# A change to a kernel

A Trainium2 kernel in raw Bass. Each change is traced through the code before it is run; then its result is given, and at the end why.

## The inputs

From the reference program:

~~~python
kernel_name = 'mk_adaln_attn_ffn_d1_seqx_r8_a2a8ef'
~~~

The reference program's inputs, by name, type and shape:

~~~text
x: float32 [64, 32, 512]
itok_B_0_15: int32 [64]
itok_B_2_6: int32 [64]
L0_cond_weights: float32 [16, 32, 32]
L0_attn_qkv_w: float32 [12288, 512]
L0_attn_out_w: float32 [512, 4096]
L0_attn_gate_w: float32 [4096, 512]
L0_attn_norm_w: float32 [4096]
L0_cond2_W_gate: float32 [1376, 512]
L0_cond2_W_up: float32 [1376, 512]
L0_cond2_W_down: float32 [512, 1376]
L0_cond2_A_gate: float32 [1, 16, 16, 512]
L0_cond2_B_gate: float32 [1, 16, 1376, 16]
L0_cond2_A_up: float32 [1, 16, 16, 512]
L0_cond2_B_up: float32 [1, 16, 1376, 16]
L0_cond2_A_down: float32 [1, 16, 16, 1376]
L0_cond2_B_down: float32 [1, 16, 512, 16]
L0_ffn_weight_real: float32 [512, 512]
L0_ffn_bias: float32 [512]
~~~

## The kernel

This version passes the check below. Parts that the changes do not touch are left out, as marked.

~~~python
from contextlib import ExitStack
import numpy as np
import concourse.bass as bass
from concourse import mybir
F32 = mybir.dt.float32
F32R = mybir.dt.float32r
I32 = mybir.dt.int32
U32 = mybir.dt.uint32
ALU = mybir.AluOpType
ACT = mybir.ActivationFunctionType
P = 128
BATCH, SEQ, HID = 64, 32, 512
TOK = BATCH * SEQ
KH = HID // P
NT = 512
NC = TOK // NT
TILES = TOK // P
TPC = NT // P
BPC = NT // SEQ
HEADS, D = 32, 128
CONDS, RANK = 16, 16
RK = CONDS * RANK // P
F = 1376
FC = -(-F // P)
EPS = 1e-5
HD = HEADS * D
UNITS = HEADS * NC
FUNITS = FC * NC
Q, K, G, O = range(4)
FOUT = KH + RK
GB = P // RANK
GT = GB * SEQ
NG = TOK // GT
GPC = NT // GT
LAST = UNITS - NC
FW_AT = [0, 512, 1024, 1536, 1792]
# ... lines 37 to 42 stand in the diff
        def sem(name):
            return ctx.enter_context(nc.semaphore(name))
        def sb(name, shape, dt=F32, scope=ctx):
            return scope.enter_context(nc.sbuf_tensor(name, shape, dt))
# ... lines 47 to 53 stand in the diff
        sq_acc = sb("sq_acc", [P, TOK])
        const = sb("const", [P, 4 + GB])
        cidx = sb("cidx", [P, TILES], I32)
        lidx = sb("lidx", [P, BATCH], I32)
        lidxf = sb("lidxf", [P, BATCH])
        lmask = sb("lmask", [P, RK, BATCH])
        ridx = sb("ridx", [P, NG], I32)
        fidx = sb("fidx", [P, 2, NG], U32)
        fstep = sb("fstep", [P, NG], U32)
        aidx = sb("aidx", [P, NG], U32)
        ones = sb("ones", [P, P])
        ident = sb("ident", [P, P])
        bias_sb = sb("bias_sb", [P, KH])
        alpha = sb("alpha", [P, KH])
        att = ExitStack()
        v_hi = sb("v_hi", [P, KH, 2 * D], F32R, att)
        v_lo = sb("v_lo", [P, KH, 2 * D], F32R, att)
        raw_v = sb("raw_v", [P, KH, 2 * D], F32, att)
        raw = sb("raw", [P, 4, HID], F32, att)
        w_hi, w_lo = [None, None], [None, None]
# ... lines 74 to 80 stand in the diff
        qt = sb("qt", [P, NT], F32, att)
        kt = sb("kt", [P, NT], F32, att)
# ... lines 83 to 95 stand in the diff
        agt = td[:, 1, :].rearrange("p (b n) -> p b n", b=2)
        bdw = sb("bdw", [P, RK, HID])
# ... lines 98 to 115 stand in the diff
        ld_w = [sem(f"ld_w{p}") for p in range(4)]
        ld_v = sem("ld_v")
        ld_m = [sem(f"ld_m{p}") for p in range(2)]
        idx_done, mixw_zero, mixw_done = sem("idx_done"), sem("mixw_zero"), sem("mixw_done")
        mix_done, mix_hi, mix_lo = sem("mix_done"), sem("mix_hi"), sem("mix_lo")
        acc_zero = sem("acc_zero")
# ... lines 122 to 124 left out
        q_sil, k_sil, v_sil, g_tanh, sq_done = sem("q_sil"), sem("k_sil"), sem("v_sil"), sem("g_tanh"), sem("sq_done")
        s_masked, t1_done, goh_done, go_done = sem("s_masked"), sem("t1_done"), sem("goh_done"), sem("go_done")
        sq_added, out_acc = sem("sq_added"), sem("out_acc")
        ld_xt = [sem(f"ld_xt{c}") for c in range(NC)]
        ld_ag = [sem(f"ld_ag{n}") for n in range(2)]
        lidxf_done, lmask_done, ridx_done = sem("lidxf_done"), sem("lmask_done"), sem("ridx_done")
        fidx_done, fidx_seen, at_done, at_copied = sem("fidx_done"), sem("fidx_seen"), sem("at_done"), sem("at_copied")
        ss_done, ms_done, rec_done, rstd_done = sem("ss_done"), sem("ms_done"), sem("rec_done"), sem("rstd_done")
        nrm_done, x1_done, x1_hi, x1_lo = sem("nrm_done"), sem("x1_done"), sem("x1_hi"), sem("x1_lo")
# ... lines 134 to 136 left out
        fh_done, fl_done = sem("fh_done"), sem("fl_done")
        fg_done, fu_done, fo_done = sem("fg_done"), sem("fu_done"), sem("fo_done")
        fg_sil, fact_done, fah_done, fal_done, f_acc = sem("fg_sil"), sem("fact_done"), sem("fah_done"), sem("fal_done"), sem("f_acc")
        ld_bd, ld_lt = sem("ld_bd"), sem("ld_lt")
        sgn_done, abs_done, asum_done, alpha_done = sem("sgn_done"), sem("abs_done"), sem("asum_done"), sem("alpha_done")
# ... lines 142 to 151 stand in the diff
            pe.matmul(dst, w_h, x_l, start=False, stop=False)
            return pe.matmul(dst, w_l, x_h, start=False, stop=last)
        block = ctx.enter_context(nc.Block())
        @block.sync
        def _(sp):
            sp.dma_start(cidx[:, :], cond_idx).then_inc(ld_small, 16)
            sp.dma_start(const[:, :], consts).then_inc(ld_small, 16)
            def load_x(c):
# ... lines 160 to 169 stand in the diff
            sp.dma_start(ridx[:, :], rank_idx).then_inc(ld_late, 16)
            sp.dma_start(bias_sb[:, :], bias).then_inc(ld_late, 16)
            sp.dma_start(ident[:, :], eye).then_inc(ld_late, 16)
            def load_head(n):
                for p in range(4):
                    sp.wait_ge(wl_done, 4 * n + p - 3)
# ... lines 176 to 178 left out
            with sp.Fori(1, HEADS // 2) as m:
                sp.wait_ge(vl_done, 2 * m)
                sp.dma_start(raw_v[:, :, :], v_w[bass.ds(m, 1)].rearrange("a p k n -> p (a k) n")
                             ).then_inc(ld_v, 16)
                load_head(2 * m)
# ... lines 184 to 190 stand in the diff
                             ).then_inc(ld_f[p], 16)
            sp.dma_start(bdw[:, :, :], bdown_w).then_inc(ld_bd, 16)
            sp.dma_start(lin_tt[:, :, :], lin_t).then_inc(ld_lt, 16)
            with sp.Fori(1, FC) as f:
                for p in range(4):
                    sp.wait_ge(fl_done, 4 * f + p - 3)
# ... lines 197 to 199 left out
            for n in range(NC * KH):
                c, o = n // KH, n % KH
                sp.wait_ge(res_done, n + 1)
                sp.dma_start(out[o, :, ck(c)], res[:, n % 4, :]).then_inc(stored[n % 4], 16)
            for r in range(4):
                sp.wait_ge(stored[r], 16 * NC * KH // 4)
        @block.gpsimd
# ... lines 207 to 213 stand in the diff
            pool.memset(sq_acc[:, :], 0.0).then_inc(acc_zero, 1)
            def load_misc(n, par):
                pool.dma_start(mb[:, par, :], misc[bass.ds(n, 1)].rearrange("a p n -> p (a n)")
                               ).then_inc(ld_m[par], 16)
# ... lines 218 to 224 stand in the diff
                    load_misc(2 * m + par, par)
            def gather_a(g):
                if g >= 2:
                    pool.wait_ge(at_done, g - 1)
                pool.indirect_dma_start(ag[:, g % 2, :], None, a_w,
                                        bass.IndirectOffsetOnAxis(ap=aidx[:, g:g + 1], axis=0)
                                        ).then_inc(ld_ag[g % 2], 16)
            def gather_fb(par):
                for g in range(NG):
                    pool.indirect_dma_start(fb[par][:, g, :], None, b_w,
                                            bass.IndirectOffsetOnAxis(ap=fidx[:, par, g:g + 1], axis=0)
                                            ).then_inc(ld_fb[par], 16)
            def split_x1(c):
                pool.wait_ge(x1_hi, c + 1)
                pool.tensor_tensor(hx_lo[:, :, ck(c)], acc[:, :, ck(c)], hx_hi[:, :, ck(c)].bitcast(F32),
                                   ALU.subtract).then_inc(x1_lo, 1)
            pool.wait_ge(ridx_done, 3)
            pool.wait_ge(out_acc, 4 * LAST)
            pool.memset(fstep[:, :], 2 * CONDS * RANK).then_inc(fidx_done, 1)
            gather_a(0)
# ... lines 245 to 262 stand in the diff
                                   ).then_inc(fidx_done, 1)
                pool.wait_ge(fidx_done, 2 * m + par)
                pool.sem_inc(fidx_seen, 1)
                gather_fb(par)
            pool.wait_ge(fidx_done, 1)
            with pool.Fori(1, FC // 2) as m:
                next_fb(m, 0)
                next_fb(m, 1)
# ... lines 271 to 287 stand in the diff
                               hx_hi[:, k, ck(c)], hx_lo[:, k, ck(c)], k == 0, k == KH - 1)
                mm.then_inc(done, 1)
            def project_v(c, half):
                for t in range(2 * half, 2 * half + 2):
                    at = col(c * TPC + t)
                    for k in range(KH):
                        mm = three(pe, bank_v[:, col(t % 2, 2 * D)], hx_hi[:, k, at], hx_lo[:, k, at],
                                   v_hi[:, k, :], v_lo[:, k, :], k == 0, k == KH - 1)
                mm.then_inc(v_done, 1)
            def attend(u, v, par, c):
# ... lines 298 to 301 left out
                for t in range(TPC):
                    mm = pe.matmul(bank_o[:, col(t)], vt[:, c * TPC + t, col(par)], sm[:, col(t)],
                                   start=True, stop=True)
                mm.then_inc(o_done, 1)
            def project_out(u, par, n):
                g = 4 * u + n
                if n == 0:
                    pe.wait_ge(go_done, u + 1)
                if not isinstance(g, int) or g > 1:
                    pe.wait_ge(out_acc, g - 1)
                three(pe, bank_out[n % 2][:, :], w_hi[par][:, O, col(n)], w_lo[par][:, O, col(n)],
                      go_hi[:, :], go_lo[:, :], True, True).then_inc(out_done, 1)
            def unit(i, j):
# ... lines 315 to 345 left out
                wait(pe, s_masked, u)
                for t in range(TPC):
                    mm = pe.matmul(bank_s[:, col(t)], kt[:, col(t)], qt[:, col(t)], start=True, stop=True)
                mm.then_inc(s_done, 1)
# ... lines 350 to 357 stand in the diff
                    unit(i, j)
            def sum_squares(c):
                pe.wait_ge(sq_added, LAST + c + 1)
                wait(pe, ms_done, c)
                pe.matmul(bank_v[:, :], ones[:, :], sq_acc[:, ck(c)], start=True, stop=True
                          ).then_inc(ss_done, 1)
            pe.wait_ge(ones_set, 1)
            for j in range(2, 8):
                unit(HEADS // 2 - 1, j)
# ... lines 367 to 375 stand in the diff
                for m in range(2):
                    for k in range(KH):
                        mm = pe.transpose(banks[m][:, col(k)], ag[:, g % 2, col(KH * m + k)], ident[:, :])
                mm.then_inc(at_done, 1)
# ... lines 380 to 388 stand in the diff
                pe.wait_ge(x1_done, g // GPC + 1)
                if g >= 2:
# ... lines 391 to 403 stand in the diff
                                   lt[:, part, col(GPC * c + g, GT)], start=False, stop=(g == GPC - 1))
                mm.then_inc(done, 1)
            def funit(i, j, front=True):
                u, c, par, f = 8 * i + j, j % 4, j // 4 % 2, 2 * i + j // 4
                bpar, bf = (j - 1) // 4 % 2, 2 * i + (j - 1) // 4
                def downs(ns):
                    for n in ns:
                        g = FOUT * (u - 1) + n
                        if n == 0:
                            pe.wait_ge(fal_done, u)
                            if (j - 1) % 4 == 0:
                                pe.wait_ge(fl_done, 4 * bf + 4)
# ... lines 416 to 425 stand in the diff
                    wait(pe, fg_sil, u)
                    up_or_gate(par, 0, c, bank_q, fg_done)
                if j > 0:
                    downs(range(3))
                if front:
                    if c == 0:
                        pe.wait_ge(fl_done, 4 * f + 2)
                    wait(pe, fact_done, u)
                    up_or_gate(par, 1, c, bank_k, fu_done)
# ... lines 435 to 458 stand in the diff
                    n = KH * c + o
                    if n >= 4:
                        pe.wait_ge(res_act, n - 3)
                    for k in range(KH):
                        pe.matmul(banks[4 + n % 4][:, :], sgn[:, k, col(o)], y_hi[:, c % 2, k, :],
                                  start=(k == 0), stop=False)
# ... lines 465 to 484 stand in the diff
            def head_hi(n, p, par):
                act.wait_ge(ld_w[p], 16 * n + 16)
                act.activation(w_hi[par][:, p, :], raw[:, p, :], ACT.Copy).then_inc(wh_done, 1)
            def v_hi_half(m, half):
                if half == 0:
# ... lines 490 to 504 stand in the diff
                               bank_v[:, :].rearrange("p (t n) -> p t n", t=2), ACT.Silu).then_inc(v_sil, 1)
            def square(u):
# ... lines 507 to 513 stand in the diff
                act.wait_ge(q_done, u + 1)
                act.activation(qt[:, :], bank_q[:, :], ACT.Silu).then_inc(q_sil, 1)
                if j > 0:
                    square(u - 1)
                if ahead:
# ... lines 519 to 524 stand in the diff
                act.activation(kt[:, :], bank_k[:, :], ACT.Silu).then_inc(k_sil, 1)
# ... lines 526 to 532 stand in the diff
                    unit(i, j)
            def root(c):
                act.wait_ge(rec_done, c + 1)
                act.activation(sq_acc[:, ck(c)], sq_acc[:, ck(c)], ACT.Sqrt).then_inc(rstd_done, 1)
            def x1_his(c):
                act.wait_ge(x1_done, c + 1)
                act.activation(hx_hi[:, :, ck(c)], acc[:, :, ck(c)], ACT.Copy).then_inc(x1_hi, 1)
            def copy_at(g):
                act.wait_ge(at_done, g + 1)
                if g >= 2:
                    act.wait_ge(rank_done, g - 1)
# ... lines 544 to 569 stand in the diff
                wait(act, fact_done, u)
                act.activation(sg, bank_q[:, :], ACT.Silu).then_inc(fg_sil, 1)
                if ahead:
                    ffn_hi(f + 1, c, 1 - par)
                act.wait_ge(fact_done, u + 1)
                act.activation(fa_hi[:, :], ft, ACT.Copy).then_inc(fah_done, 1)
            for p in range(4):
                ffn_hi(0, p, 0)
            funit(0, 0)
            funit(0, 1)
            with act.Fori(0, FC // 2 - 1) as i:
                for j in range(2, 10):
# ... lines 582 to 593 stand in the diff
                    act.wait_ge(y_done, n + 1)
                    if c >= 2 and o == 0:
                        act.wait_ge(lin_done, KH * (c - 1))
                    act.activation(y_hi[:, c % 2, o, :], acc[:, o, ck(c)], ACT.Copy).then_inc(yh_done, 1)
            y_his(0)
            for c in range(NC):
# ... lines 600 to 611 left out
        def _(dve):
# ... lines 613 to 615 left out
            dve.memset(mixw[:, :, :], 0.0).then_inc(mixw_zero, 1)
            def head_lo(n, p, par):
                dve.wait_ge(wh_done, 4 * n + p + 1)
                dve.tensor_tensor(w_lo[par][:, p, :], raw[:, p, :], w_hi[par][:, p, :].bitcast(F32),
                                  ALU.subtract).then_inc(wl_done, 1)
            def v_lo_half(m, half):
                dve.wait_ge(vh_done, 2 * m + half + 1)
# ... lines 623 to 657 stand in the diff
                                  bank_s[:, :].rearrange("p (t n) -> p t n", t=TPC),
                                  mb[:, par, 0:P].unsqueeze(1).to_broadcast([P, TPC, P]),
                                  ALU.mult).then_inc(s_masked, 1)
            def gate_o(u, par, c):
                dve.wait_ge(g_tanh, u + 1)
                dve.wait_ge(sq_done, u + 1)
                dve.scalar_tensor_tensor(out=t1[:, :], in0=tg[:, :], scalar=1.0, in1=bank_o[:, :],
                                         op0=ALU.add, op1=ALU.mult).then_inc(t1_done, 1)
# ... lines 666 to 669 left out
                dve.scalar_tensor_tensor(out=go_lo[:, :], in0=t1[:, :], scalar=mb[:, par, P:P + 1],
                                         in1=go_hi[:, :].bitcast(F32), op0=ALU.mult, op1=ALU.subtract
                                         ).then_inc(go_done, 1)
                dve.tensor_tensor(sq_acc[:, ck(c)], sq_acc[:, ck(c)], sq[:, :], ALU.add
                                  ).then_inc(sq_added, 1)
            def add_out(u, c, n):
# ... lines 676 to 686 stand in the diff
                        v_lo_half(m + 1, c)
                if j > 0:
                    add_out(u - 1, bc, 0)
                    add_out(u - 1, bc, 1)
                if c == 0:
                    dve.wait_ge(ld_m[par], 16 * (i + j // 8) + 16)
                mask_s(u, par)
# ... lines 694 to 702 stand in the diff
            def mean(c):
                at = sq_acc[:, ck(c)]
                dve.wait_ge(ss_done, c + 1)
                dve.tensor_scalar(at, bank_v[:, :], 4.0 / HD, EPS, ALU.mult, ALU.add).then_inc(ms_done, 1)
                dve.wait_ge(ms_done, c + 1)
                dve.reciprocal(at, at).then_inc(rec_done, 1)
            def norm(c):
                at = acc[:, :, ck(c)]
                dve.wait_ge(rstd_done, c + 1)
                dve.tensor_tensor(at, at, sq_acc[:, ck(c)].unsqueeze(1).to_broadcast([P, KH, NT]),
# ... lines 713 to 745 stand in the diff
                dve.wait_ge(fo_done, FOUT * u + n + 1)
                dst = acc[:, n, ck(c)] if n < KH else td[:, n - KH, ck(c)]
                dve.tensor_tensor(dst, dst, bank_f[(FOUT * j + n) % 4][:, :], ALU.add).then_inc(f_acc, 1)
            def funit(i, j, front=True, ahead=True):
                u, c, par, f = 8 * i + j, j % 4, j // 4 % 2, 2 * i + j // 4
                if j > 0:
                    for n in range(3):
                        add_down(u - 1, j - 1, n)
                if ahead:
                    ffn_lo(f + 1, c, 1 - par)
                if j > 0:
                    for n in range(3, FOUT):
                        add_down(u - 1, j - 1, n)
                if front:
                    dve.wait_ge(fu_done, u + 1)
                    dve.wait_ge(fg_sil, u + 1)
                    dve.tensor_tensor(ft, sg, bank_k[:, :], ALU.mult).then_inc(fact_done, 1)
                    dve.wait_ge(fah_done, u + 1)
                    dve.tensor_tensor(fa_lo[:, :], ft, fa_hi[:, :].bitcast(F32), ALU.subtract
                                      ).then_inc(fal_done, 1)
            for p in range(4):
                ffn_lo(0, p, 0)
            funit(0, 0)
            dve.wait_ge(facc_zero, 1 + NC)
            funit(0, 1)
# ... lines 771 to 801 stand in the diff
                for o in range(KH):
# ... lines 803 to 805 left out
                    dve.tensor_tensor(r, r, hx_hi[:, o, ck(c)].bitcast(F32), ALU.add).then_inc(res_a, 1)
                    dve.wait_ge(res_a, n + 1)
                    dve.tensor_tensor(r, r, hx_lo[:, o, ck(c)].bitcast(F32), ALU.add).then_inc(res_done, 1)
# ... lines 809 to 819 left out
def kernel(**inputs):
# ... lines 821 to 825 left out
    def chunked(w):
        return np.asarray(w).reshape(-1, KH, P).transpose(2, 1, 0)
# ... lines 828 to 835 left out
    norm = np.asarray(inputs["L0_attn_norm_w"]).reshape(HEADS, D, 1)
# ... lines 837 to 851 left out
    a_w = np.concatenate([np.asarray(inputs[n])[0].reshape(CONDS * RANK, HID)
                          for n in ("L0_cond2_A_gate", "L0_cond2_A_up")], 1)
    bdown = np.asarray(inputs["L0_cond2_B_down"])[0].transpose(0, 2, 1).reshape(RK, P, HID).transpose(1, 0, 2)
    lin = np.asarray(inputs["L0_ffn_weight_real"])
    rows = np.arange(P)
    consts = np.stack([rows % SEQ, rows // RANK, rows // RANK + P // RANK, rows % RANK]
# ... lines 858 to 864 stand in the diff
        consts=consts, eye=np.eye(P, dtype=np.float32),
        cond_w=np.asarray(inputs["L0_cond_weights"]).reshape(CONDS * SEQ, SEQ),
        head_w=head_w, v_w=v_w, misc=misc, a_w=a_w, ffn_w=ffn_w, b_w=b_w, bdown_w=bdown,
        lin_t=chunked(lin),
        bias=np.asarray(inputs["L0_ffn_bias"]).reshape(KH, P).T,
# ... lines 870 to 879 left out
~~~

## The check

Each version is built for the chip and then run in the instruction-level simulator with its race detector on. The run must end, and the outputs must be finite and agree with the reference within bounds. A version can fail by a data race, a semaphore race, a deadlock, NaN or inf, wrong values, a read of memory that it has not written, or a refusal by the build. The simulator fills memory that was never written with NaN and refuses most reads of bytes that still belong to an earlier tile.

## Change 1, to the kernel above

~~~diff
--- before.py
+++ after.py
@@ -37,6 +37,10 @@
 def wait(eng, sem, value):
     if not isinstance(value, int) or value > 0:
         eng.wait_ge(sem, value)
+def ck(c):
+    return slice(c * NT, (c + 1) * NT)
+def col(n, w=P):
+    return slice(n * w, (n + 1) * w)
 def build(nc, x_tok, x_t, cond_idx, lora_idx, rank_idx, consts, eye, cond_w, head_w, v_w, misc, a_w,
           ffn_w, b_w, bdown_w, lin_t, bias, out):
     with ExitStack() as ctx:
@@ -47,7 +51,9 @@
         banks = [ctx.enter_context(nc.psum_tensor(f"bank{n}", [P, NT], F32)) for n in range(8)]
         bank_q, bank_k, bank_g, bank_v, bank_s, bank_o, bank_x0, bank_x1 = banks
         bank_out = [bank_x0, bank_x1]
+        bank_rank = [bank_s, bank_g]
         bank_f = [bank_s, bank_o, bank_x0, bank_x1]
+        bank_bd = [bank_g, bank_v]
         acc = sb("acc", [P, KH, TOK])
         hx_hi = sb("hx_hi", [P, KH, TOK], F32R)
         hx_lo = sb("hx_lo", [P, KH, TOK], F32R)
@@ -74,7 +80,8 @@
         w_hi[0] = sb("w_hi0", [P, 4, HID], F32R, att)
         w_lo[0] = sb("w_lo0", [P, 4, HID], F32R, att)
         mixw = sb("mixw", [P, TILES, P], F32, att)
-        gath = sb("gath", [P, TILES, 2 * SEQ], F32, att)
+        gath = sb("gath", [P, TILES, SEQ], F32, att)
+        sm = sb("sm", [P, NT], F32, att)
         w_hi[1] = sb("w_hi1", [P, 4, HID], F32R, att)
         w_lo[1] = sb("w_lo1", [P, 4, HID], F32R, att)
         mb = sb("mb", [P, 2, P + 1], F32, att)
@@ -83,13 +90,13 @@
         vt = sb("vt", [P, TILES, 2 * D], F32, att)
         tg = sb("tg", [P, NT], F32, att)
         sq = sb("sq", [P, NT], F32, att)
-        sm = sb("sm", [P, NT], F32, att)
         t1 = sb("t1", [P, NT], F32, att)
         go_hi = sb("go_hi", [P, NT], F32R, att)
         go_lo = sb("go_lo", [P, NT], F32R, att)
         gidx = sb("gidx", [P, TILES], U32, att)
         att.close()
         lt = sb("lt", [P, 4, TOK])
+        x_c = [lt[:, c, :].rearrange("p (k n) -> p k n", k=KH) for c in range(NC)]
         fb = [lt[:, 2 + par, :].rearrange("p (g n) -> p g n", g=NG) for par in range(2)]
         td = sb("td", [P, RK, TOK])
         ag = td[:, 0, :].rearrange("p (b n) -> p b n", b=2)
@@ -98,18 +105,20 @@
         lin_tt = sb("lin_tt", [P, KH, HID])
         ffn = ExitStack()
         fraw = sb("fraw", [P, FW_AT[-1]], F32, ffn)
-        fw_hi = sb("fw_hi", [P, 2, FW_AT[-1]], F32R, ffn)
-        fw_lo = sb("fw_lo", [P, 2, FW_AT[-1]], F32R, ffn)
         fa_hi = sb("fa_hi", [P, NT], F32R, ffn)
         fa_lo = sb("fa_lo", [P, NT], F32R, ffn)
+        fw_hi, fw_lo = [], []
+        for par in range(2):
+            fw_hi.append(sb(f"fw_hi{par}", [P, FW_AT[-1]], F32R, ffn))
+            fw_lo.append(sb(f"fw_lo{par}", [P, FW_AT[-1]], F32R, ffn))
         sg = sq_acc[:, 0:NT]
         ft = sq_acc[:, NT:2 * NT]
         ffn.close()
-        sgn = sb("sgn", [P, KH, HID], F32R)
         y_hi = sb("y_hi", [P, 2, KH, NT], F32R)
         y_lo = sb("y_lo", [P, 2, KH, NT], F32R)
+        sgn = sb("sgn", [P, KH, HID], F32R)
         res = lt[:, 0, :].rearrange("p (r n) -> p r n", r=4)
-        absw = lt[:, 1, :].rearrange("p (k n) -> p k n", k=KH)
+        absw = [fraw[:, col(k, HID)] for k in range(KH - 1)] + [sq_acc[:, 2 * NT:2 * NT + HID]]
         ld_small, ones_set, ld_late = sem("ld_small"), sem("ones_set"), sem("ld_late")
         ld_gath = [sem(f"ld_gath{c}") for c in range(NC)]
         ld_x = [sem(f"ld_x{c}") for c in range(NC)]
@@ -142,10 +151,8 @@
         td_masked, bd_done, y_done, yh_done, yl_done = sem("td_masked"), sem("bd_done"), sem("y_done"), sem("yh_done"), sem("yl_done")
         lin_done, res_act, res_a, res_done = sem("lin_done"), sem("res_act"), sem("res_a"), sem("res_done")
         stored = [sem(f"stored{r}") for r in range(4)]
-        def ck(c):
-            return slice(c * NT, (c + 1) * NT)
-        def col(n, w=P):
-            return slice(n * w, (n + 1) * w)
+        def bank_mix(n):
+            return banks[n] if n < KH else [bank_o, bank_x0, bank_x1][(n - KH) % 3]
         x_tiles = acc[:, :, :].rearrange("p k (a n) -> p (k a) n", n=HID)
         def three(pe, dst, w_h, w_l, x_h, x_l, first, last):
             pe.matmul(dst, w_h, x_h, start=first, stop=False)
@@ -160,10 +167,10 @@
                 at = slice(c * TPC, (c + 1) * TPC)
                 sp.dma_start(x_tiles[:, at, :], x_tok[:, at, :]).then_inc(ld_x[c], 16)
             load_x(0)
-            load_x(1)
             sp.dma_start(raw_v[:, :, :], v_w[0]).then_inc(ld_v, 16)
             for p in range(4):
                 sp.dma_start(raw[:, p, :], head_w[0, p]).then_inc(ld_w[p], 16)
+            load_x(1)
             load_x(2)
             load_x(3)
             sp.dma_start(lidx[:, :], lora_idx).then_inc(ld_late, 16)
@@ -184,7 +191,7 @@
                 load_head(2 * m + 1)
             sp.wait_ge(out_acc, 4 * LAST)
             for c in range(NC):
-                sp.dma_start(lt[:, :, ck(c)], x_t[:, :, ck(c)]).then_inc(ld_xt[c], 16)
+                sp.dma_start(lt[:, c, :], x_t[:, c, :]).then_inc(ld_xt[c], 16)
             sp.wait_ge(out_acc, 4 * UNITS)
             for p in range(4):
                 sp.dma_start(fraw[:, FW_AT[p]:FW_AT[p + 1]], ffn_w[0, :, FW_AT[p]:FW_AT[p + 1]]
@@ -207,7 +214,7 @@
         def _(pool):
             pool.wait_ge(idx_done, 1)
             for t in range(TILES):
-                pool.indirect_dma_start(gath[:, t, 0:SEQ], None, cond_w,
+                pool.indirect_dma_start(gath[:, t, :], None, cond_w,
                                         bass.IndirectOffsetOnAxis(ap=gidx[:, t:t + 1], axis=0)
                                         ).then_inc(ld_gath[t // TPC], 16)
             pool.memset(ones[:, :], 1.0).then_inc(ones_set, 1)
@@ -218,7 +225,8 @@
             load_misc(0, 0)
             load_misc(1, 1)
             pool.wait_ge(mix_done, NC * KH)
-            pool.memset(acc[:, :, :], 0.0).then_inc(acc_zero, 1)
+            for c in range(NC):
+                pool.memset(acc[:, :, ck(c)], 0.0).then_inc(acc_zero, 1)
             with pool.Fori(1, HEADS // 2) as m:
                 for par in range(2):
                     pool.wait_ge(go_done, 8 * m - 4 + 4 * par)
@@ -245,18 +253,18 @@
             gather_a(1)
             for c in range(NC):
                 if c == NC - 1:
-                    pool.wait_ge(x1_done, NC)
+                    pool.wait_ge(x1_done, NC - 1)
                     gather_fb(0)
                 split_x1(c)
                 if c < NC - 1:
                     gather_a(2 * c + 2)
                     gather_a(2 * c + 3)
-            gather_fb(1)
             pool.wait_ge(x1_lo, NC)
             for c in range(NC):
                 pool.wait_ge(rank_done, GPC * (c + 1))
                 pool.memset(acc[:, :, ck(c)], 0.0).then_inc(facc_zero, 1)
             pool.memset(td[:, :, :], 0.0).then_inc(facc_zero, 1)
+            gather_fb(1)
             def next_fb(m, par):
                 pool.wait_ge(fu_done, 8 * m - 4 + 4 * par)
                 pool.tensor_tensor(fidx[:, par, :], fidx[:, par, :], fstep[:, :], ALU.add
@@ -271,17 +279,17 @@
             next_fb(FC // 2, 0)
         @block.tensor
         def _(pe):
-            for n in range(NC * KH):
-                c, k = n // KH, n % KH
-                if k == 0:
-                    pe.wait_ge(ld_x[c], 16)
-                    pe.wait_ge(mixw_done, 4 * (c + 1))
-                if n >= 8:
-                    pe.wait_ge(mix_lo, n - 7)
-                for t in range(TPC):
-                    mm = pe.matmul(banks[n % 8][:, col(t)], x_tiles[:, c * TPC + t, col(k)],
-                                   mixw[:, c * TPC + t, :], start=True, stop=True)
-                mm.then_inc(mix_done, 1)
+            def mix(c):
+                pe.wait_ge(ld_x[c], 16)
+                pe.wait_ge(mixw_done, 4 * (c + 1))
+                for k in range(KH):
+                    n = KH * c + k
+                    if n > KH + 2:
+                        pe.wait_ge(mix_lo, n - 2)
+                    for t in range(TPC):
+                        mm = pe.matmul(bank_mix(n)[:, col(t)], x_tiles[:, c * TPC + t, col(k)],
+                                       mixw[:, c * TPC + t, :], start=True, stop=True)
+                    mm.then_inc(mix_done, 1)
             def project(par, part, c, dst, done):
                 for k in range(KH):
                     mm = three(pe, dst[:, :], w_hi[par][:, part, col(k)], w_lo[par][:, part, col(k)],
@@ -350,8 +358,12 @@
                 if j > 0:
                     project_out(u - 1, bpar, 2)
                     project_out(u - 1, bpar, 3)
+            mix(0)
+            pe.wait_ge(mix_lo, KH)
+            unit(0, 0)
+            for c in range(1, NC):
+                mix(c)
             pe.wait_ge(mix_lo, NC * KH)
-            unit(0, 0)
             unit(0, 1)
             with pe.Fori(0, HEADS // 2 - 1) as i:
                 for j in range(2, 10):
@@ -367,9 +379,6 @@
                 if j >= 5:
                     sum_squares(j - 5)
             attend(UNITS - 1, 4 * (HEADS // 2), 1, NC - 1)
-            for n in range(4):
-                project_out(UNITS - 1, 1, n)
-            sum_squares(NC - 1)
             def transpose_a(g):
                 pe.wait_ge(ld_ag[g % 2], 16 * (g // 2) + 16)
                 wait(pe, at_copied, 2 * g)
@@ -380,9 +389,14 @@
             pe.wait_ge(q_sil, UNITS)
             pe.wait_ge(k_sil, UNITS)
             pe.wait_ge(ld_late, 64)
-            pe.wait_ge(go_done, UNITS)
             transpose_a(0)
+            pe.wait_ge(s_masked, UNITS)
+            pe.wait_ge(g_tanh, UNITS)
             for g in range(NG):
+                if g == 2:
+                    for n in range(4):
+                        project_out(UNITS - 1, 1, n)
+                    sum_squares(NC - 1)
                 if g + 1 < NG:
                     transpose_a(g + 1)
                 pe.wait_ge(at_copied, 2 * g + 2)
@@ -391,13 +405,13 @@
                     pe.wait_ge(rank_masked, g - 1)
                 for m in range(2):
                     for k in range(KH):
-                        mm = pe.matmul(banks[4 + g % 2][:, col(m, GT)], agt[:, g % 2, col(KH * m + k)],
+                        mm = pe.matmul(bank_rank[g % 2][:, col(m, GT)], agt[:, g % 2, col(KH * m + k)],
                                        acc[:, k, col(g, GT)], start=(k == 0), stop=(k == KH - 1))
                 mm.then_inc(rank_done, 1)
             def up_or_gate(par, part, c, dst, done):
                 for k in range(KH):
                     at = slice(FW_AT[part] + k * P, FW_AT[part] + (k + 1) * P)
-                    three(pe, dst[:, :], fw_hi[:, par, at], fw_lo[:, par, at],
+                    three(pe, dst[:, :], fw_hi[par][:, at], fw_lo[par][:, at],
                           hx_hi[:, k, ck(c)], hx_lo[:, k, ck(c)], k == 0, False)
                 for g in range(GPC):
                     mm = pe.matmul(dst[:, col(g, GT)], fb[par][:, GPC * c + g, col(part)],
@@ -416,10 +430,12 @@
                         if not isinstance(g, int) or g > 3:
                             pe.wait_ge(f_acc, g - 3)
                         at = slice(FW_AT[2] + n * P, FW_AT[2] + (n + 1) * P)
-                        three(pe, bank_f[(FOUT * (j - 1) + n) % 4][:, :], fw_hi[:, bpar, at],
-                              fw_lo[:, bpar, at], fa_hi[:, :], fa_lo[:, :], True, True
+                        three(pe, bank_f[(FOUT * (j - 1) + n) % 4][:, :], fw_hi[bpar][:, at],
+                              fw_lo[bpar][:, at], fa_hi[:, :], fa_lo[:, :], True, True
                               ).then_inc(fo_done, 1)
                 if front:
+                    if isinstance(i, int) and i == 0:
+                        pe.wait_ge(x1_lo, c + 1)
                     if c == 0:
                         pe.wait_ge(fl_done, 4 * f + 1)
                         pe.wait_ge(ld_fb[par], 16 * NG * (i + j // 8) + 16 * NG)
@@ -435,24 +451,37 @@
                 if j > 0:
                     downs(range(3, FOUT))
             pe.wait_ge(rank_masked, NG)
-            pe.wait_ge(x1_lo, NC)
             funit(0, 0)
             funit(0, 1)
+            pe.wait_ge(x1_lo, NC)
             with pe.Fori(0, FC // 2 - 1) as i:
                 for j in range(2, 10):
                     funit(i, j)
-            for j in range(2, 13):
-                funit(FC // 2 - 1, j, front=j < 12)
             def bdown(c):
                 pe.wait_ge(td_masked, c + 1)
                 for o in range(KH):
                     n = KH * c + o
-                    if n >= 4:
-                        pe.wait_ge(y_done, n - 3)
+                    if n >= 2:
+                        pe.wait_ge(y_done, n - 1)
                     for r in range(RK):
-                        mm = pe.matmul(banks[n % 4][:, :], bdw[:, r, col(o)], td[:, r, ck(c)],
+                        mm = pe.matmul(bank_bd[n % 2][:, :], bdw[:, r, col(o)], td[:, r, ck(c)],
                                        start=(r == 0), stop=(r == RK - 1))
                     mm.then_inc(bd_done, 1)
+            def sum_weights():
+                pe.wait_ge(abs_done, KH)
+                for o in range(KH):
+                    for k in range(KH):
+                        mm = pe.matmul(bank_bd[0][:, o:o + 1], absw[k][:, col(o)], ones[:, 0:1],
+                                       start=(k == 0), stop=(k == KH - 1))
+                mm.then_inc(asum_done, 1)
+            for j in range(2, 13):
+                funit(FC // 2 - 1, j, front=j < 12)
+                if j == 9:
+                    sum_weights()
+                    pe.wait_ge(alpha_done, 1)
+                    pe.wait_ge(ld_bd, 16)
+                if j >= 10:
+                    bdown(j - 10)
             def linear(c):
                 pe.wait_ge(yl_done, KH * (c + 1))
                 for o in range(KH):
@@ -465,20 +494,10 @@
                         mm = pe.matmul(banks[4 + n % 4][:, :], sgn[:, k, col(o)], y_lo[:, c % 2, k, :],
                                        start=False, stop=(k == KH - 1))
                     mm.then_inc(lin_done, 1)
+            bdown(NC - 1)
             pe.wait_ge(f_acc, FOUT * FUNITS)
-            pe.wait_ge(ld_bd, 16)
-            bdown(0)
-            pe.wait_ge(abs_done, KH)
-            for o in range(KH):
-                for k in range(KH):
-                    mm = pe.matmul(banks[4][:, o:o + 1], absw[:, k, col(o)], ones[:, 0:1],
-                                   start=(k == 0), stop=(k == KH - 1))
-            mm.then_inc(asum_done, 1)
-            pe.wait_ge(alpha_done, 1)
             pe.wait_ge(sgn_done, KH)
             for c in range(NC):
-                if c + 1 < NC:
-                    bdown(c + 1)
                 linear(c)
         @block.scalar
         def _(act):
@@ -490,15 +509,11 @@
                     act.wait_ge(ld_v, 16 * m + 16)
                 at = slice(2 * half, 2 * half + 2)
                 act.activation(v_hi[:, at, :], raw_v[:, at, :], ACT.Copy).then_inc(vh_done, 1)
-            for n in range(NC * KH):
-                c, k = n // KH, n % KH
-                if n == 8:
-                    v_hi_half(0, 0)
-                    v_hi_half(0, 1)
-                    for p in range(4):
-                        head_hi(0, p, 0)
-                act.wait_ge(mix_done, n + 1)
-                act.activation(hx_hi[:, k, ck(c)], banks[n % 8][:, :], ACT.Copy).then_inc(mix_hi, 1)
+            def mix_his(c):
+                for k in range(KH):
+                    act.wait_ge(mix_done, KH * c + k + 1)
+                    act.activation(hx_hi[:, k, ck(c)], bank_mix(KH * c + k)[:, :], ACT.Copy
+                                   ).then_inc(mix_hi, 1)
             def silu_v(u_v, c, half):
                 act.wait_ge(v_done, 2 * u_v + half + 1)
                 act.activation(vt[:, c * TPC + 2 * half:c * TPC + 2 * half + 2, :],
@@ -507,7 +522,7 @@
                 act.wait_ge(o_done, u + 1)
                 wait(act, sq_added, u)
                 act.activation(sq[:, :], bank_o[:, :], ACT.Square).then_inc(sq_done, 1)
-            def unit(i, j, ahead=True):
+            def unit(i, j, ahead=True, extra=None):
                 u, c, par, h, m = 8 * i + j, j % 4, j // 4 % 2, 2 * i + j // 4, i + j // 8
                 if par == 0:
                     silu_v(4 * m + c, c, 0)
@@ -519,6 +534,8 @@
                     head_hi(h + 1, c, 1 - par)
                     if par == 1 and c < 2:
                         v_hi_half(m + 1, c)
+                if extra:
+                    extra()
                 if par == 0:
                     silu_v(4 * m + c, c, 1)
                 act.wait_ge(k_done, u + 1)
@@ -526,7 +543,14 @@
                 act.wait_ge(g_done, u + 1)
                 wait(act, t1_done, u)
                 act.activation(tg[:, :], bank_g[:, :], ACT.Tanh, scale=0.5).then_inc(g_tanh, 1)
+            mix_his(0)
+            v_hi_half(0, 0)
+            v_hi_half(0, 1)
+            for p in range(4):
+                head_hi(0, p, 0)
             unit(0, 0)
+            for c in range(1, NC):
+                mix_his(c)
             unit(0, 1)
             with act.Fori(0, HEADS // 2 - 1) as i:
                 for j in range(2, 10):
@@ -544,26 +568,29 @@
                 for m in range(2):
                     act.activation(agt[:, g % 2, col(m, HID)], banks[m][:, :], ACT.Copy
                                    ).then_inc(at_copied, 1)
+            def between():
+                root(1)
+                x1_his(0)
             for j in range(2, 8):
-                unit(HEADS // 2 - 1, j, ahead=j < 4)
-                if j >= 6:
-                    root(j - 6)
+                unit(HEADS // 2 - 1, j, ahead=j < 4, extra={6: lambda: root(0), 7: between}.get(j))
             square(UNITS - 1)
-            x1_his(0)
-            root(2)
             copy_at(0)
             copy_at(1)
+            root(2)
             x1_his(1)
+            copy_at(2)
+            copy_at(3)
             root(3)
-            for c in range(1, NC):
-                copy_at(2 * c)
-                copy_at(2 * c + 1)
-                if c + 1 < NC:
-                    x1_his(c + 1)
+            x1_his(2)
+            copy_at(4)
+            copy_at(5)
+            x1_his(3)
+            copy_at(6)
+            copy_at(7)
             def ffn_hi(f, p, par):
                 act.wait_ge(ld_f[p], 16 * f + 16)
                 at = slice(FW_AT[p], FW_AT[p + 1])
-                act.activation(fw_hi[:, par, at], fraw[:, at], ACT.Copy).then_inc(fh_done, 1)
+                act.activation(fw_hi[par][:, at], fraw[:, at], ACT.Copy).then_inc(fh_done, 1)
             def funit(i, j, ahead=True):
                 u, c, par, f = 8 * i + j, j % 4, j // 4 % 2, 2 * i + j // 4
                 act.wait_ge(fg_done, u + 1)
@@ -582,12 +609,16 @@
                     funit(i, j)
             for j in range(2, 12):
                 funit(FC // 2 - 1, j, ahead=j < 8)
-            act.wait_ge(f_acc, FOUT * FUNITS)
-            act.wait_ge(ld_lt, 16)
-            for k in range(KH):
-                act.activation(absw[:, k, :], lin_tt[:, k, :], ACT.Abs).then_inc(abs_done, 1)
-            for k in range(KH):
-                act.activation(sgn[:, k, :], lin_tt[:, k, :], ACT.Sign).then_inc(sgn_done, 1)
+                if j == 8:
+                    act.wait_ge(fl_done, 4 * FC)
+                    act.wait_ge(ld_lt, 16)
+                    for k in range(KH):
+                        act.activation(absw[k], lin_tt[:, k, :], ACT.Abs).then_inc(abs_done, 1)
+                if j == 9:
+                    act.wait_ge(fo_done, FOUT * (FUNITS - NC))
+                    for k in range(KH):
+                        act.activation(sgn[:, k, :], lin_tt[:, k, :], ACT.Sign).then_inc(sgn_done, 1)
+            act.wait_ge(fo_done, FOUT * FUNITS)
             def y_his(c):
                 for o in range(KH):
                     n = KH * c + o
@@ -623,35 +654,26 @@
                 at = slice(2 * half, 2 * half + 2)
                 dve.tensor_tensor(v_lo[:, at, :], raw_v[:, at, :], v_hi[:, at, :].bitcast(F32),
                                   ALU.subtract).then_inc(vl_done, 1)
-            dve.wait_ge(mixw_zero, 1)
-            for c in range(NC):
+            def mixing_weights(c):
                 ts = slice(c * TPC, (c + 1) * TPC)
                 dve.wait_ge(ld_gath[c], 16 * TPC)
                 for b in range(4):
                     rows = slice(SEQ * b, SEQ * (b + 1))
-                    dve.tensor_copy(mixw[rows, ts, rows], gath[rows, ts, 0:SEQ]).then_inc(mixw_done, 1)
-            for n in range(NC * KH):
-                c, k = n // KH, n % KH
-                if n == 8:
-                    v_lo_half(0, 0)
-                    v_lo_half(0, 1)
-                    for p in range(4):
-                        head_lo(0, p, 0)
-                dve.wait_ge(mix_hi, n + 1)
-                dve.tensor_tensor(hx_lo[:, k, ck(c)], banks[n % 8][:, :], hx_hi[:, k, ck(c)].bitcast(F32),
-                                  ALU.subtract).then_inc(mix_lo, 1)
-            dve.wait_ge(ld_late, 64)
-            dve.tensor_scalar(aidx[:, :], ridx[:, :], float(RANK), const[:, 3:4], ALU.mult, ALU.add
-                              ).then_inc(ridx_done, 1)
-            dve.wait_ge(ridx_done, 1)
-            for par in range(2):
-                dve.tensor_scalar(fidx[:, par, :], aidx[:, :], float(par * CONDS * RANK), None, ALU.add
-                                  ).then_inc(ridx_done, 1)
-            dve.tensor_copy(lidxf[:, :], lidx[:, :]).then_inc(lidxf_done, 1)
-            dve.wait_ge(lidxf_done, 1)
-            for r in range(RK):
-                dve.tensor_scalar(lmask[:, r, :], lidxf[:, :], const[:, 1 + r:2 + r], 0.5,
-                                  ALU.is_equal, ALU.mult).then_inc(lmask_done, 1)
+                    dve.tensor_copy(mixw[rows, ts, rows], gath[rows, ts, :]).then_inc(mixw_done, 1)
+            def mix_los(c):
+                for k in range(KH):
+                    dve.wait_ge(mix_hi, KH * c + k + 1)
+                    dve.tensor_tensor(hx_lo[:, k, ck(c)], bank_mix(KH * c + k)[:, :],
+                                      hx_hi[:, k, ck(c)].bitcast(F32), ALU.subtract).then_inc(mix_lo, 1)
+            dve.wait_ge(mixw_zero, 1)
+            mixing_weights(0)
+            mix_los(0)
+            v_lo_half(0, 0)
+            v_lo_half(0, 1)
+            for p in range(4):
+                head_lo(0, p, 0)
+            for c in range(1, NC):
+                mixing_weights(c)
             def mask_s(u, par):
                 dve.wait_ge(s_done, u + 1)
                 dve.tensor_tensor(sm[:, :].rearrange("p (t n) -> p t n", t=TPC),
@@ -676,11 +698,13 @@
                 dve.wait_ge(out_done, 4 * u + n + 1)
                 dve.tensor_tensor(acc[:, n, ck(c)], acc[:, n, ck(c)], bank_out[n % 2][:, :], ALU.add
                                   ).then_inc(out_acc, 1)
-            def unit(i, j, ahead=True):
+            def unit(i, j, ahead=True, extra=None):
                 u, c, par, h, m = 8 * i + j, j % 4, j // 4 % 2, 2 * i + j // 4, i + j // 8
                 bc, bpar = (j - 1) % 4, (j - 1) // 4 % 2
                 if j > 0:
                     gate_o(u - 1, bpar, bc)
+                if extra:
+                    extra()
                 if ahead:
                     head_lo(h + 1, c, 1 - par)
                     if par == 1 and c < 2:
@@ -694,9 +718,24 @@
                 if j > 0:
                     add_out(u - 1, bc, 2)
                     add_out(u - 1, bc, 3)
+            unit(0, 0)
+            for c in range(1, NC):
+                mix_los(c)
             dve.wait_ge(acc_zero, 2)
-            unit(0, 0)
             unit(0, 1)
+            dve.wait_ge(acc_zero, 1 + NC)
+            dve.wait_ge(ld_late, 64)
+            dve.tensor_scalar(aidx[:, :], ridx[:, :], float(RANK), const[:, 3:4], ALU.mult, ALU.add
+                              ).then_inc(ridx_done, 1)
+            dve.wait_ge(ridx_done, 1)
+            for par in range(2):
+                dve.tensor_scalar(fidx[:, par, :], aidx[:, :], float(par * CONDS * RANK), None, ALU.add
+                                  ).then_inc(ridx_done, 1)
+            dve.tensor_copy(lidxf[:, :], lidx[:, :]).then_inc(lidxf_done, 1)
+            dve.wait_ge(lidxf_done, 1)
+            for r in range(RK):
+                dve.tensor_scalar(lmask[:, r, :], lidxf[:, :], const[:, 1 + r:2 + r], 0.5,
+                                  ALU.is_equal, ALU.mult).then_inc(lmask_done, 1)
             with dve.Fori(0, HEADS // 2 - 1) as i:
                 for j in range(2, 10):
                     unit(i, j)
@@ -713,33 +752,35 @@
                                   ALU.mult).then_inc(nrm_done, 1)
                 dve.wait_ge(nrm_done, c + 1)
                 dve.wait_ge(ld_xt[c], 16)
-                dve.tensor_tensor(at, at, lt[:, :, ck(c)], ALU.add).then_inc(x1_done, 1)
+                dve.tensor_tensor(at, at, x_c[c], ALU.add).then_inc(x1_done, 1)
             def mask_ranks(g):
                 dve.wait_ge(rank_done, g + 1)
                 dve.tensor_tensor(lt[:, 0:2, col(g, GT)].rearrange("p m (b s) -> p m b s", s=SEQ),
-                                  banks[4 + g % 2][:, :].rearrange("p (m b s) -> p m b s", m=2, s=SEQ),
+                                  bank_rank[g % 2][:, :].rearrange("p (m b s) -> p m b s", m=2, s=SEQ),
                                   const[:, 4:4 + GB].unsqueeze(1).unsqueeze(3).to_broadcast([P, 2, GB, SEQ]),
                                   ALU.mult).then_inc(rank_masked, 1)
             for j in range(2, 8):
-                unit(HEADS // 2 - 1, j, ahead=j < 4)
-                if j >= 5:
+                unit(HEADS // 2 - 1, j, ahead=j < 4,
+                     extra={6: lambda: norm(0), 7: lambda: norm(1)}.get(j))
+                if j in (5, 6):
                     mean(j - 5)
-                if j >= 7:
-                    norm(j - 7)
             gate_o(UNITS - 1, 1, NC - 1)
+            mask_ranks(0)
+            mask_ranks(1)
             for n in range(4):
                 add_out(UNITS - 1, NC - 1, n)
-            mean(NC - 1)
-            norm(1)
-            for c in range(NC):
-                mask_ranks(GPC * c)
-                mask_ranks(GPC * c + 1)
-                if c + 2 < NC:
-                    norm(c + 2)
+            mean(2)
+            norm(2)
+            mask_ranks(2)
+            mean(3)
+            mask_ranks(3)
+            norm(3)
+            for g in range(4, NG):
+                mask_ranks(g)
             def ffn_lo(f, p, par):
                 dve.wait_ge(fh_done, 4 * f + p + 1)
                 at = slice(FW_AT[p], FW_AT[p + 1])
-                dve.tensor_tensor(fw_lo[:, par, at], fraw[:, at], fw_hi[:, par, at].bitcast(F32),
+                dve.tensor_tensor(fw_lo[par][:, at], fraw[:, at], fw_hi[par][:, at].bitcast(F32),
                                   ALU.subtract).then_inc(fl_done, 1)
             def add_down(u, j, n):
                 c = j % 4
@@ -771,31 +812,39 @@
             with dve.Fori(0, FC // 2 - 1) as i:
                 for j in range(2, 10):
                     funit(i, j)
-            for j in range(2, 13):
-                funit(FC // 2 - 1, j, front=j < 12, ahead=j < 8)
             dve.wait_ge(lmask_done, RK)
-            for c in range(NC):
+            def mask_td(c):
+                dve.wait_ge(f_acc, FOUT * (FUNITS - NC + c + 1))
                 for r in range(RK):
                     at = td[:, r, ck(c)].rearrange("p (b s) -> p b s", s=SEQ)
                     half = lmask[:, r, c * BPC:(c + 1) * BPC].unsqueeze(2).to_broadcast([P, BPC, SEQ])
                     m = dve.tensor_tensor(at, at, half, ALU.mult)
                 m.then_inc(td_masked, 1)
-                if c == 0:
-                    dve.wait_ge(asum_done, 1)
-                    dve.tensor_scalar(alpha[:, :], banks[4][:, 0:KH], 1.0 / HID, None, ALU.mult
-                                      ).then_inc(alpha_done, 1)
-            def y_los(c):
+            def add_bdown(c):
                 for o in range(KH):
                     n = KH * c + o
                     dve.wait_ge(bd_done, n + 1)
-                    dve.tensor_tensor(acc[:, o, ck(c)], acc[:, o, ck(c)], banks[n % 4][:, :], ALU.add
+                    dve.tensor_tensor(acc[:, o, ck(c)], acc[:, o, ck(c)], bank_bd[n % 2][:, :], ALU.add
                                       ).then_inc(y_done, 1)
+            for j in range(2, 13):
+                funit(FC // 2 - 1, j, front=j < 12, ahead=j < 8)
+                if j == 9:
+                    dve.wait_ge(asum_done, 1)
+                    dve.tensor_scalar(alpha[:, :], bank_bd[0][:, 0:KH], 1.0 / HID, None, ALU.mult
+                                      ).then_inc(alpha_done, 1)
+                if 10 <= j < 12:
+                    add_bdown(j - 10)
+                if j >= 9:
+                    mask_td(j - 9)
+            add_bdown(2)
+            def y_los(c):
                 for o in range(KH):
                     n = KH * c + o
                     dve.wait_ge(yh_done, n + 1)
                     dve.tensor_tensor(y_lo[:, c % 2, o, :], acc[:, o, ck(c)],
                                       y_hi[:, c % 2, o, :].bitcast(F32), ALU.subtract).then_inc(yl_done, 1)
             y_los(0)
+            add_bdown(3)
             for c in range(NC):
                 if c + 1 < NC:
                     y_los(c + 1)
@@ -858,7 +907,7 @@
                       + [0.5 * (rows // RANK == j) for j in range(GB)], 1).astype(np.float32)
     arrays = dict(
         x_tok=x.reshape(TILES, P, HID).transpose(1, 0, 2),
-        x_t=chunked(x.reshape(TOK, HID)),
+        x_t=x.reshape(NC, NT, KH, P).transpose(3, 0, 2, 1).reshape(P, NC, KH * NT),
         cond_idx=np.repeat(cond.reshape(TILES, 4).T, SEQ, 0),
         lora_idx=np.repeat(lora.reshape(1, BATCH), P, 0),
         rank_idx=np.repeat(lora.reshape(NG, GB).T, RANK, 0),
~~~

### Trace

1. The hunks, in order.
   - `ck`/`col` move to module level.
   - `bank_rank` (s, g) and `bank_bd` (g, v) are new.
   - `gath` is halved and `sm` follows it.
   - `x_c` views of `lt` are new.
   - `fw_hi`/`fw_lo` are split per parity after `fa_*`; `sgn` goes after `y_lo`; `absw` lies in `fraw` and `sq_acc`.
   - `bank_mix` is new.
   - SP loads are reordered, and `lt` is loaded per chunk.
   - Pool: four `acc` memsets, `gather_fb(0)` at `x1_done` 3, `gather_fb(1)` after the memsets.
   - PE: mix per chunk around `unit(0, 0)`, late `project_out`, `sum_weights` and `bdown` inside the FFN tail.
   - ACT and DVE are reordered to match. Host `x_t` is relaid.

2. SBUF offsets in bytes from the start of `att`. `v_hi`, `v_lo`, `raw_v`, `raw` take 0–20480; `w_hi0`/`w_lo0` reach 36864; `mixw` 45056; `gath` 47104; `sm` 49152; `w_hi1`/`w_lo1` 65536; `mb` 66568; `qt`, `kt` 70688; `vt` 87072; then `tg`, `sq`, `t1`, `go_hi`, `go_lo` to 97312. The overlay is `lt` 0–32768, `td` –49152, `bdw` –53248, `lin_tt` –61440, `fraw` –68608, `fa_hi`, `fa_lo` –72704, `fw_hi0` –79872, `fw_lo0` –87040, `fw_hi1` –94208, `fw_lo1` –101376. After `ffn.close()`: `y_hi` 61440–77824, `y_lo` –94208, `sgn` –102400. The old order also ended at 102400, so space does not grow.

3. New overlap: `agt[:, 1]` (45056–49152) now covers `sm`. Can `copy_at(1)` overwrite it while `attend(UNITS - 1, ...)` reads? ACT waits `at_done` 2, raised by `transpose_a(1)`, which PE issues after that attend. The Trainium skill's TensorE page states that MATMULs complete in program order, and a transpose is a MATMUL, so the reads are over.

4. First mixing. `bank_mix` gives n = 0..3 banks 0–3, then o, x0, x1 in turn. For n = 7, `mix_lo` 5 covers n = 4 in the same bank; for n = 15, `mix_lo` 13 covers n = 12. `unit(0, 0)` follows `mix_lo` 4 and takes chunk 0 only. Its middle lines are left out; the printed `project` and `project_v` index chunk c, and the scores read only `kt` and `qt`. `mix_lo` 16 precedes `unit(0, 1)`, the first to use o, x0 and x1.

5. Is there a cycle at the start? DVE does `mixing_weights(1..3)` before its `unit(0, 0)`, so PE's `mixw_done` 8, 12, 16 need nothing later. ACT's `head_hi(1, 0, 1)` needs a load released by `wl_done` 1, from DVE's earlier `head_lo(0, 0, 0)`. No engine waits on a successor.

6. `acc` zeroing. `acc_zero` counts `sq_acc` (1), then chunks 0..3 (2..5), all on Pool. `unit(0, 1)` adds only unit 0, chunk 0, after value 2. Value 5 precedes the Fori. The memsets follow `mix_done` 16, so PE has finished with `x_tiles`. The index arithmetic moved after it still precedes Pool's `ridx_done` 3 need and waits for `ld_late` 64, four DMAs.

7. `x_t` layout: `reshape(NC, NT, KH, P).transpose(3, 0, 2, 1)` gives [P, NC, KH, NT], and `x_c[c]` splits (k n), matching `chunked`'s k, p split. Who overwrites it? `mask_ranks` writes `lt[:, 0:2]`, holding chunks 0 and 1; DVE has run `norm(0)` and `norm(1)` by then. `fb[0]` is chunk 2, guarded by `x1_done` 3. `fb[1]` is chunk 3, guarded by `x1_lo` 4. Each overwrite is covered.

8. Attention tail, units j = 5..7. PE's `sum_squares(0)` wants `sq_added` 125, from DVE's `gate_o(124)` at j = 5; `mean(0)` follows. ACT at j = 6 runs `square(125)` before `root(0)`, so DVE's `gate_o(125)` then `norm(0)` proceed. At j = 7 ACT runs `square(126)`, `root(1)` (`rec_done` 2 from DVE's `mean(1)` after j = 6), and `x1_his(0)`. The k silu comes after, but `mean(1)` needs only PE's j = 6. No cycle. The `acc` chunk 0 sums finished at j = 5, and `hx_hi` chunk 0 was last projected at u = 124, whose `g_done` ACT had waited for.

9. Rank loop. `go_done` UNITS was removed before `transpose_a(0)`: banks q, k are covered by `q_sil`, `k_sil`; s, g by `s_masked`, `g_tanh`. g = 0, 1 need `x1_done` 1 and `at_copied` 4, both reachable before `root(2)`. `transpose_a(2)`, at g = 1, needs `gather_a(2)` after `split_x1(0)`, released by `x1_his(0)`. At g = 2 PE runs `project_out(127, n)`; DVE has masked ranks 0 and 1, then adds, then `mean(2)`, which lets `sum_squares(3)` pass `ms_done` 3.

10. Further: `copy_at(2)`, `copy_at(3)` follow `root(2)` and `x1_his(1)`; g = 3 wants `at_copied` 8, `x1_done` 2, `rank_masked` 2. DVE then does `mask_ranks(3)`, `norm(3)`; `root(3)` needs `mean(3)`, already issued. g = 4 wants `x1_done` 3; g = 6 wants 4, from `norm(3)`. Pool's `gather_a(6)` needs `x1_hi` 3, given by `x1_his(2)` before `copy_at(4)`. The chain closes.

11. FFN entry. `funit(0, 0)` waits `x1_lo` 1, `funit(0, 1)` waits 2, and 4 precedes the Fori. Pool's memsets follow `x1_lo` 4 and `rank_done`; DVE's existing `facc_zero` 5 guards the first adds. `rank_masked` 8 releases banks s and g.

12. FFN tail: FC = 11, FUNITS = 44, u = 32 + j. `absw` waits `fl_done` 44, so `fraw` is no longer read; its first three slices end at column 1536 of 1792, and `sq_acc` columns 1024–1535 lie past `sg`, `ft`. `sgn` overlaps `fw_lo1`, last used by f = 9: `fo_done` 240 is exactly the downs through u = 39. `y_hi`/`y_lo` follow `fo_done` 264, and PE's absw reads come earlier on its queue.

13. Waits there: at j = 9 PE needs `abs_done` 4 (ACT after j = 8); DVE's alpha needs `asum_done`; ACT's j = 9 does not need alpha. `mask_td(0)` wants `f_acc` 246, met by DVE's j = 9. `bdown(0)` at j = 10 then has `td_masked` 1; n = 2 waits `y_done` 1, from `add_bdown(0)` after DVE's j = 10. `bdown(2)` at j = 12 is consumed by `add_bdown(2)` after the loop. `bdown(3)`, n = 14, waits `y_done` 13; DVE reaches `add_bdown(3)` after `y_los(0)`, needing only `y_his(0)`, whose waits are `y_done` 4 and `fo_done` 264. No cycle.

14. PSUM: `bank_bd` is g, v; FFN uses q, k and s, o, x0, x1. The alpha read of `bank_bd[0]` precedes `bdown(0)` through `alpha_done`. `linear` uses banks 4–7 after `f_acc` 264. In `sum_weights` the column groups run one after another, so a later start clears only bits, not finished data. Operands stay F32, one bank each.

15. Weighing: no fault found. The riskiest access is `agt[:, 1]` over `sm`, closed by `act.wait_ge(at_done, g + 1)` with PE order; next is `sgn` over `fw_lo1`, closed by `act.wait_ge(fo_done, FOUT * (FUNITS - NC))`. The left-out PE unit lines leave some doubt. The forecast is a pass.

Verdict before the run: it passes the check (chance of passing: 88 in 100).

### Result

The version passed the check.

## Why change 1 passed

A near version deadlocked:

~~~text
DeadlockException: Deadlock detected!
simulate(): machine quiescent with 46 timeline(s) still parked — deadlock:
  core 0 I-208: parked on SemWait { wait: SyncWait { sync_type: semaphore, id: 201, ant_name: Some("res_done"), wait_mode: sem_ge_imm, wait_value: Some(1), wait_reg: None }, receive_overhead_ns: 0 }
  core 0 I-3713: parked on SemWait { wait: SyncWait { sync_type: semaphore, id: 195, ant_name: Some("y_done"), wait_mode: sem_ge_imm, wait_value: Some(1), wait_reg: None }, receive_overhead_ns: 29 }
  core 0 I-4573: parked on SemWait { wait: SyncWait { sync_type: semaphore, id: 179, ant_name: Some("fg_done"), wait_mode: sem_ge_imm, wait_value: S
~~~

From that version to this one:

~~~diff
--- before.py
+++ after.py
@@ -833,8 +833,9 @@
                     dve.tensor_scalar(alpha[:, :], bank_bd[0][:, 0:KH], 1.0 / HID, None, ALU.mult
                                       ).then_inc(alpha_done, 1)
+                if 10 <= j < 12:
+                    add_bdown(j - 10)
                 if j >= 9:
                     mask_td(j - 9)
-                if j >= 11:
-                    add_bdown(j - 11)
+            add_bdown(2)
             def y_los(c):
                 for o in range(KH):
@@ -844,5 +845,4 @@
                                       y_hi[:, c % 2, o, :].bitcast(F32), ALU.subtract).then_inc(yl_done, 1)
             y_los(0)
-            add_bdown(2)
             add_bdown(3)
             for c in range(NC):
~~~

The tightest place is the tail, where PE runs `bdown(j - 10)` between `funit` calls with only two banks in `bank_bd`. At n = 2, `bdown(0)` waits `y_done` 1 before reusing a bank, and PE cannot start `funit(FC // 2 - 1, 11)` until that wait is met. DVE must therefore run `add_bdown(0)` before its own j = 11 unit. `if 10 <= j < 12: add_bdown(j - 10)` does this. Its `bd_done` 1 comes from `bdown(0)`, fed by `mask_td(0)` after j = 9.

The near version called `add_bdown(j - 11)` under `if j >= 11`, after DVE's j = 11 unit. That unit first adds the downs of u = 42, which PE issues only in its j = 11 unit, behind the `y_done` wait. PE and DVE wait for each other. The message shows `y_done` parked at 1, fitting PE at n = 2. The waits on `fg_done` (likely ACT's j = 11) and `res_done` 1 (SP's first store) follow from it.

The rule comes from the code: each engine runs its stream in order, and the wait before the third bank use must be met by work already reachable on DVE.

On a chip. No chip run of this version is shown, and a pass in the simulator leaves that open.

The trace in hindsight. The forecast was right. Step 13 decided it: "n = 2 waits `y_done` 1, from `add_bdown(0)` after DVE's j = 10" is the very order the near version lacked. It did not say why j = 11 would be too late. The bank rotation of step 4, and the counts 246, 240 and 264 recount correctly. Step 15 ranked `agt[:, 1]` over `sm` as riskiest, while the near version broke at the bank hand-over of step 13. Steps 4 and 15 leaned on left-out PE unit lines, and the pass settles that doubt for the simulator only.

To carry over. When a stage is interleaved into another loop on two engines with fewer banks than outputs per stage, find the first bank-reuse wait and check that the consumer drains that bank before it enters the next iteration that needs the blocked producer.
